# A change to a kernel

A Trainium2 kernel in raw Bass. Each change is traced through the code before it is run; then its result is given, and at the end why.

## The inputs

The reference program's inputs, by name, type and shape:

~~~text
x: float32 [2, 256, 512]
ctx_4096: float32 [2, 512, 512]
mask_BxSxS2_ff0: float32 [2, 256, 512]
g_xattn: float32 [4]
g_ffn: float32 [4]
L0_xattn_x1_scale: float32 [1]
L0_xattn_x1_zp: float32 [1]
L0_xattn_x2_scale: float32 [1]
L0_xattn_x2_zp: float32 [1]
L0_ffn_W_org: float32 [512, 512]
L0_ffn_lora_down: float32 [8, 512, 64]
L0_ffn_lora_up: float32 [8, 64, 512]
L0_ffn_lora_keys: float32 [8, 128]
L0_ffn_Wq: float32 [128, 512]
L1_xattn_Wq: float32 [512, 4096]
L1_xattn_Wk: float32 [512, 1024]
L1_xattn_Wv: float32 [512, 1024]
L1_xattn_Wo: float32 [4096, 512]
L1_xattn_q_norm_w: float32 [128]
L1_xattn_k_norm_w: float32 [128]
L1_ffn_c1_w: float32 [16, 512]
L1_ffn_c2_w: float32 [1792, 16]
L1_ffn_w1: float32 [1792, 512]
L1_ffn_w2t: float32 [1792, 512]
L2_xattn_wq: float32 [512, 4096]
L2_xattn_wk: float32 [512, 1024]
L2_xattn_wv: float32 [512, 1024]
L2_xattn_wo: float32 [4096, 512]
L2_ffn_W: float32 [512, 512]
L2_ffn_b: float32 [512]
L2_ffn_A: float32 [4, 8, 512]
L2_ffn_Bm: float32 [4, 512, 8]
L2_ffn_Wr: float32 [4, 512]
L3_xattn_Wq: float32 [1536, 512]
L3_xattn_Wk: float32 [384, 512]
L3_xattn_Wv: float32 [384, 512]
L3_xattn_Wo: float32 [512, 1536]
L3_ffn_gate_w: float32 [513, 3]
L3_ffn_gate_b: float32 [3]
L3_ffn_w1: float32 [3, 512, 512]
L3_ffn_b1: float32 [3, 512]
L3_ffn_w2: float32 [3, 512, 512]
L3_ffn_b2: float32 [3, 512]
~~~

## The kernel

This version passes the check below. Parts that the changes do not touch are left out, as marked.

~~~python
from contextlib import ExitStack
import numpy as np
import concourse.bass as bass
from concourse import mybir
F32 = mybir.dt.float32
BF16 = mybir.dt.bfloat16
ALU = mybir.AluOpType
ACT = mybir.ActivationFunctionType
AX = mybir.AxisListType
P = 128
D = 512
DC = D // P
# ... lines 13 to 25 left out
class Chain:
    def __init__(self, eng, sem):
        self.eng, self.sem, self.n = eng, sem, 0
    def __call__(self, ins):
        self.n += 1
        ins.then_inc(self.sem, 1)
        self.eng.wait_ge(self.sem, self.n)
# ... lines 33 to 40 left out
        self.xT = [self.sb(f"x_normed_T_{part}", [P, DC, TOK], BF16) for part in ("hi", "lo")]
        self.ctxT = [self.sb(f"context_T_{part}", [P, DC, NB * SC], BF16) for part in ("hi", "lo")]
        self.qkv_raw = self.sb("round_weights", [P, DC * (2 + GROUP) * P])
        self.qkv = [self.sb(f"round_weights_{part}", [P, DC * (2 + GROUP) * P], BF16) for part in ("hi", "lo")]
# ... lines 45 to 60 left out
class LayerNorm:
    def __init__(self, core, turn=True):
        self.c, self.n, self.turns = core, core.norms, core.turns
        core.norms, core.turns = core.norms + 1, core.turns + turn
        if self.n == 0:
            core.ln_sems = [core.sem(f"ln_{s}") for s in (
                "stats_done", "rstd_done", "normed", "turned", "hi_done", "lo_done")]
        self.stats_done, self.rstd_done, self.normed, self.turned, self.hi_done, self.lo_done = core.ln_sems
    def wait_stats(self, eng, k):
        eng.wait_ge(self.stats_done, 2 * NT * self.n + k)
    def wait_rstd(self, eng, k):
        eng.wait_ge(self.rstd_done, 2 * self.n + k)
    def wait_normed(self, eng, k):
        eng.wait_ge(self.normed, NT * self.n + k)
    def wait_turned(self, eng, k):
        eng.wait_ge(self.turned, DC * self.turns + k)
    def wait_hi(self, eng, k):
        eng.wait_ge(self.hi_done, DC * self.turns + k)
    def wait_lo(self, eng, k):
        eng.wait_ge(self.lo_done, DC * self.turns + k)
    def vector_norm(self, dve):
# ... lines 82 to 89 left out
        for t in range(NT):
            dve.tensor_scalar(c.xn[:, t, :], c.x[:, t, :], c.meanvar[:, t, 0:1], c.rstd[:, t:t + 1],
                              ALU.subtract, ALU.mult).then_inc(self.normed, 1)
# ... lines 93 to 98 left out
    def tensor_turn(self, pe):
        c = self.c
        for d in range(DC):
            for t in range(NT):
                if d == 0:
                    self.wait_normed(pe, t + 1)
                last = pe.transpose(c.bank(d, P, at=t * P), c.xn[:, t, d * P:(d + 1) * P], c.ident[:])
            last.then_inc(self.turned, 1)
    def scalar_hi(self, act):
        c = self.c
        for d in range(DC):
            self.wait_turned(act, d + 1)
            act.activation(c.xT[0][:, d, :], c.bank(d), ACT.Copy).then_inc(self.hi_done, 1)
    def vector_lo(self, dve):
        c = self.c
        for d in range(DC):
            self.wait_hi(dve, d + 1)
            dve.tensor_tensor(c.xT[1][:, d, :], c.bank(d), c.xT[0][:, d, :], ALU.subtract)\
               .then_inc(self.lo_done, 1)
    def wait_parts(self, eng):
        self.wait_hi(eng, DC)
        self.wait_lo(eng, DC)
def setup_and_quant_product(nc, core, a):
    c = core
    KT = SC // P
    ln = LayerNorm(c, turn=False)
# ... lines 125 to 132 left out
    with ExitStack() as st:
# ... lines 134 to 150 left out
        with nc.Block() as block:
# ... lines 152 to 159 left out
            def _(pool):
# ... lines 161 to 169 left out
                ln.gpsimd(pool)
                for d in range(DC):
                    pool.wait_ge(ctxT_hi, d + 1)
                    pool.tensor_tensor(c.ctxT[1][:, d, :], ctxT_raw[:, d, :], c.ctxT[0][:, d, :],
                                       ALU.subtract).then_inc(ctxT_lo, 1)
# ... lines 175 to 186 left out
            def _(dve):
                link = Chain(dve, q_chain)
                dve.wait_ge(loaded_x, 16)
                ln.vector_norm(dve)
# ... lines 191 to 196 left out
                for t in range(NT):
                    ln.wait_normed(dve, t + 1)
# ... lines 199 to 245 left out
class Attention:
# ... lines 247 to 251 left out
    def __init__(self, core, tag, gate, heads, hd, latents, w_qkv, norm=False, rope=False, mask=False):
# ... lines 253 to 261 left out
        if norm:
            self.jobs = [("Q0", 0, 0), ("Q1", 1, 0), ("K0", 2, 0), ("K1", 3, 0), ("N", 4, 1), ("R0", 6, 0),
                         ("R1", 6, 1), ("V0", 7, 0), ("V1", 7, 1)]
        elif rope:
            self.jobs = [("K0", 0, 0), ("Q0", 2, 0), ("Q1", 4, 0), ("V0", 6, 0)]
        else:
            self.jobs = [("K0", 0, 0), ("Q0", 1, 0), ("K1", 2, 0), ("Q1", 3, 0), ("V0", 6, 0), ("V1", 7, 0)]
        names = self.names = [j[0] for j in self.jobs]
        self.order = "QKV" if norm else "KQV"
        self.by = {"raw": [n[0] == "V" or (n[0] in "KQ" and not rope) for n in names], "act": [n != "N" for n in names],
# ... lines 272 to 277 left out
        signals = {
            "qkv_loaded": 16 * G, "wo_loaded": 16 * G, "extra_loaded": 16 * (2 * norm + 4 * rope + mask),
            "qkv_hi": 3 * G, "qkv_lo": 3 * G, "wo_hi": 4 * G, "wo_lo": 4 * G,
            "job_made": 2 * G * J, "job_raw": 2 * G * self.total["raw"], "job_act": 2 * G * self.total["act"], "job_dve": 2 * G * self.total["dve"],
# ... lines 282 to 286 left out
        self.before, found = {}, []
# ... lines 288 to 296 left out
    def need(self, eng, sem, g, per, more):
        if isinstance(g, int):
            if per * g + more > 0:
                eng.wait_ge(sem, self.before[sem.name] + per * g + more)
        else:
            assert per + more > 0
            eng.wait_ge(sem, g * per + (more + self.before[sem.name]))
# ... lines 304 to 319 left out
    def raw(self, ahead, j):
        return self.job_sb[(ahead * self.total["raw"] + self.count("raw", j)) % 2]
# ... lines 322 to 328 left out
    def job_cols(self, name):
        return {"K0": (0, SC), "K1": (SC, self.NK), "Q0": (0, 2), "Q1": (2, 4), "R0": (0, SC),
# ... lines 331 to 353 left out
    def wait_bank7(self, pe, g, last):
# ... lines 355 to 361 left out
        if not self.by["raw"][j]:
            self.need(pe, self.job_dve, g, *self.through("dve", ahead, j))
        else:
            self.need(pe, self.job_raw, g, *self.through("raw", ahead, j))
    def pe_job(self, pe, g, ahead, j, name, last7):
        c, b = self.c, ahead % 2
        HD = self.HD
# ... lines 369 to 378 left out
        if name[0] == "K":
            lo, hi = self.job_cols(name)
            src = c.ctxT if name == "K0" else c.xT
            base = b * SC if name == "K0" else b * SQ
# ... lines 383 to 424 left out
    def pe_slot(self, pe, g, s, live):
        c, U = self.c, self.UNITS
        HD = self.HD
# ... lines 428 to 481 left out
    def piece_cols(self, part):
        HD = self.HD
# ... lines 484 to 497 left out
    def act_raw(self, act, g, ahead, j, name):
        if not self.by["raw"][j]:
# ... lines 500 to 505 left out
        lo, hi = self.job_cols(name)
        n, parts = {"K": (hi - lo, self.HD), "Q": (BANK, self.HD), "V": ((hi - lo) * self.HD, P)}[name[0]]
        act.activation(self.raw(ahead, j)[0:parts, 0:n], self.c.bank(self.job_bank(j), n, parts), ACT.Copy).then_inc(self.job_raw, 1)
    def act_job(self, act, g, ahead, j, name):
# ... lines 510 to 522 left out
        else:
            raw = self.raw(ahead, j)
            self.need(act, self.job_raw, g, *self.through("raw", ahead, j))
            if name[0] == "K":
                lo, hi = self.job_cols(name)
                if self.norm:
                    act.activation(self.k_sq[0][:, lo:hi], raw[:, 0:hi - lo], ACT.Square)
                    last = act.activation(self.k_sq[1][:, lo:hi], raw[:, 0:hi - lo], ACT.Square)
                else:
                    last = act.activation(self.kT[b][0][0:HD, lo:hi], raw[0:HD, 0:hi - lo], ACT.Copy)
            elif name[0] == "Q":
                if self.norm:
                    lo, hi = self.job_cols(name)
                    act.activation(self.target(name, b, 0), raw[:], ACT.Copy, scale=self.qw[:, 0:1])
                    act.activation(self.q_sq[0][:, lo * SQ:hi * SQ], raw[:], ACT.Square)
                    last = act.activation(self.q_sq[1][:, lo * SQ:hi * SQ], raw[:], ACT.Square)
                else:
                    last = act.activation(self.target(name, b, 0), raw[0:HD, :], ACT.Copy)
            else:
                lo, hi = self.job_cols(name)
                last = act.activation(self.target(name, b, 0), raw[:, 0:(hi - lo) * HD], ACT.Copy)
        last.then_inc(self.job_act, 1)
    def target(self, name, b, part):
        lo, hi = self.job_cols(name)
# ... lines 547 to 562 left out
    def act_slot(self, act, g, s, live):
        c, U, HD = self.c, self.UNITS, self.HD
        if live:
# ... lines 566 to 568 left out
            E = self.E[s % 4]
# ... lines 570 to 605 left out
    def dve_job(self, dve, g, ahead, j, name, part=None):
# ... lines 607 to 611 left out
        if name == "N":
# ... lines 613 to 622 left out
            last = dve.tensor_tensor(self.r_parts[1][:], self.r[:, 0:self.KB], self.r_parts[0][:], ALU.subtract)
# ... lines 624 to 637 left out
        elif name[0] == "K":
            lo, hi = self.job_cols(name)
            self.need(dve, self.job_raw, g, *self.through("raw", ahead, j))
            self.need(dve, self.job_pool, g, *self.through("pool", ahead - 1, self.names.index("R1")))
            last = dve.tensor_scalar(self.k_raw[:, lo:hi], self.raw(ahead, j)[:, 0:hi - lo], self.kw[:, 0:1], None,
                                     ALU.mult)
        else:
            self.need(dve, self.job_act, g, *act_counts)
            last = dve.scalar_tensor_tensor(self.target(name, b, 1), self.raw(ahead, j)[:], self.qw[:, 0:1],
                                            self.target(name, b, 0), ALU.mult, ALU.subtract)
        last.then_inc(self.job_dve, 1)
    def dve_turned(self, dve, g, s, i):
        U, u = self.UNITS, s - self.LAG
        if self.has(g, U, u):
# ... lines 652 to 655 left out
            dve.tensor_tensor(self.pT[q % 2][1][:, blocks, h * P:(h + 1) * P],
                              self.c.bank(4 + m % 2, self.PER * P).rearrange("p (k q) -> p k q", q=P),
                              self.pT[q % 2][0][:, blocks, h * P:(h + 1) * P],
                              ALU.subtract).then_inc(self.pT_lo, 1)
    def dve_slot(self, dve, g, s, live):
# ... lines 661 to 695 left out
        if (s - self.WO + 1) % 4 == 0 and self.has(g, 4, q):
            self.need(dve, self.o_hi, g, 4, q + 1)
            dve.tensor_tensor(self.oT[q % 2][1][0:HD, :], c.bank(6, BANK, HD), self.oT[q % 2][0][0:HD, :],
                              ALU.subtract).then_inc(self.o_lo, 1)
# ... lines 700 to 713 left out
    def pool_split_qkv(self, pool, g, more, part):
        cols = self.piece_cols(part)
        self.need(pool, self.qkv_hi, g, 3, 3 * more + part + 1)
        pool.tensor_tensor(self.qkv[1][:, :, cols], self.qkv_raw[:, :, cols], self.qkv[0][:, :, cols],
                           ALU.subtract).then_inc(self.qkv_lo, 1)
    def pool_job(self, pool, g, ahead, j, name):
# ... lines 720 to 738 left out
        else:
            lo, hi = self.job_cols(name)
            n, parts = {"K": (hi - lo, HD), "Q": (BANK, HD), "V": ((hi - lo) * HD, P)}[name[0]]
            src = self.raw(ahead, j)[0:parts, 0:n]
        self.need(pool, self.job_act, g, *self.through("act", ahead, j))
        low, high = dst or (self.target(name, b, 1), self.target(name, b, 0))
        pool.tensor_tensor(low, src, high, ALU.subtract).then_inc(self.job_pool, 1)
    def pool_slot(self, pool, g, s, live):
        for j, name, ahead in self.slot_jobs(g, s, 0):
            self.pool_job(pool, g, ahead, j, name)
        if live and 7 <= s < 7 + GROUP:
            h = s - 7
            self.need(pool, self.wo_hi, g, 4, h + 1)
            pool.tensor_tensor(self.wo[1][0:self.HD, h, :], self.wo_raw[0:self.HD, h, :],
                               self.wo[0][0:self.HD, h, :], ALU.subtract).then_inc(self.wo_lo, 1)
# ... lines 754 to 757 left out
    def rounds(self, eng, slot):
        for s in range(self.UNITS):
            slot(eng, 0, s, True)
        with eng.Fori(1, self.G - 1) as g:
            for s in range(self.UNITS):
                slot(eng, g, s, True)
        for s in range(self.UNITS):
            slot(eng, self.G - 1, s, True)
        for s in range(self.LAST):
            slot(eng, self.G, s, False)
# ... lines 768 to 773 left out
            self.act_split_qkv(act, 0, 0, part)
    def first_lo(self, pool):
        for part in range(3):
            self.pool_split_qkv(pool, 0, 0, part)
    def run(self, w_o, extra):
        c, HD, ln = self.c, self.HD, LayerNorm(self.c)
        with ExitStack() as st:
            sb = lambda name, shape, dt=F32: c.sb(f"{self.tag}_{name}", shape, dt, st)
            pair = lambda name, shape: [sb(f"{name}_{p}", shape, BF16) for p in ("hi", "lo")]
            self.wo_raw, self.wo = sb("wo_raw", [P, GROUP, D]), pair("wo", [P, GROUP, D])
            self.kT = [pair(f"kT{b}", [P, self.NK]) for b in range(NB)]
            self.qT = [pair(f"qT{b}", [P, GROUP, SQ]) for b in range(NB)]
            self.v = [pair(f"v{b}", [P, self.KB, HD]) for b in range(NB)]
            self.job_sb = [sb(f"job{i}", [P, BANK]) for i in range(2)]
            self.E = [sb(f"probs{i}", [P, self.NK]) for i in range(4)]
            self.pT = [pair(f"pT{i}", [P, self.KB, GROUP * P]) for i in range(2)]
            self.oT = [pair(f"oT{i}", [P, GROUP * P]) for i in range(2)]
            self.top, self.bias, self.sums, self.recip = (
                sb(n, [P, self.UNITS]) for n in ("score_max", "exp_bias", "exp_sums", "exp_recip"))
            loads = []
            if self.norm:
                self.k_sq, self.q_sq = ([sb(n, [P, w])] + pair(n, [P, w]) for n, w in (
                    ("k_sq", self.NK), ("q_sq", GROUP * SQ)))
                self.k_raw, self.r_parts = sb("k_raw", [P, self.NK]), pair("inv_rms", [P, self.KB])
                self.ms, self.r = sb("mean_sq", [P, self.KB + 8]), sb("inv_rms", [P, self.KB + 8])
                self.q_scale = [sb(f"q_scale{b}", [P, 8]) for b in range(NB)]
                self.q_scale_neg = [sb(f"q_scale_neg{b}", [P, 8]) for b in range(NB)]
                self.qw, self.kw = sb("q_norm_w", [P, 1]), sb("k_norm_w", [P, 1])
                loads = [(self.qw, "qw"), (self.kw, "kw")]
            if self.rope:
                self.rot, self.rot2 = ([sb(f"{n}{i}", [P, BANK]) for i in range(2)] for n in ("rot", "rot_swap"))
                self.k_cos, self.k_sin, self.q_cos, self.q_sin = (
                    sb(n, [P, BANK]) for n in ("k_cos", "k_sin", "q_cos", "q_sin"))
                loads = [(self.k_cos, "k_cos"), (self.k_sin, "k_sin"), (self.q_cos, "q_cos"), (self.q_sin, "q_sin")]
            if self.mask:
                self.mask_sb = sb("mask", [P, NT, self.NK])
                loads.append((self.mask_sb, "mask"))
            WQKV, WO = DC * self.W, GROUP * D
            with c.nc.Block() as block:
                @block.sync
                def _(sp):
                    def load_wo(at):
                        sp.dma_start(self.wo_raw[0:HD].rearrange("p h n -> p (h n)"), w_o[:, at])\
                          .then_inc(self.wo_loaded, 16)
                    for dst, name in loads:
                        sp.dma_start(dst[:], extra[name]).then_inc(self.extra_loaded, 16)
                    self.load_qkv(sp, slice(WQKV, 2 * WQKV))
                    load_wo(slice(0, WO))
                    with sp.Fori(1, self.G - 1) as g:
                        self.need(sp, self.qkv_lo, g, 3, 3)
                        self.load_qkv(sp, bass.ds(g * WQKV + WQKV, WQKV))
                        self.need(sp, self.wo_lo, g, 4, 0)
                        load_wo(bass.ds(g * WO, WO))
                    self.need(sp, self.wo_lo, self.G - 1, 4, 0)
                    load_wo(slice((self.G - 1) * WO, self.G * WO))
                @block.gpsimd
                def _(pool):
                    ln.gpsimd(pool)
                    for j, (name, *_) in enumerate(self.jobs):
                        self.pool_job(pool, 0, 0, j, name)
                    self.rounds(pool, self.pool_slot)
                @block.scalar
                def _(act):
                    ln.scalar_hi(act)
                    if loads:
                        self.need(act, self.extra_loaded, 0, 0, 16 * len(loads))
                    for j, (name, *_) in enumerate(self.jobs):
                        self.act_raw(act, 0, 0, j, name)
                        self.act_job(act, 0, 0, j, name)
                    self.rounds(act, self.act_slot)
                @block.vector
                def _(dve):
                    ln.vector_norm(dve)
                    ln.vector_lo(dve)
                    if loads:
                        self.need(dve, self.extra_loaded, 0, 0, 16 * len(loads))
                    for j, (name, *_) in enumerate(self.jobs):
                        self.dve_job(dve, 0, 0, j, name, 0)
                        if name == "N":
                            self.dve_job(dve, 0, 0, j, name, 1)
# ... lines 854 to 864 stand in the diff
        self.c, self.tag, self.st, self.items = core, tag, st, []
        self.hi_done, self.lo_done = core.sem(f"{tag}_w_hi"), core.sem(f"{tag}_w_lo")
    def add(self, name, shape, raw=None):
        if raw is None:
            raw = self.c.sb(f"{self.tag}_{name}_raw", shape, F32, self.st)
        hi, lo = (self.c.sb(f"{self.tag}_{name}_{p}", shape, BF16, self.st) for p in ("hi", "lo"))
        self.items.append((raw, hi, lo, self.c.sem(f"{self.tag}_{name}_loaded")))
        return raw, [hi, lo]
    def load(self, sp, i, src):
        sp.dma_start(self.items[i][0][:], src).then_inc(self.items[i][3], 16)
    def scalar_hi(self, act, i):
# ... lines 876 to 885 stand in the diff
def lora_experts(nc, core, a, after):
    c, E, R, K = core, 8, 64, 128
    ln = LayerNorm(c)
    S = lambda n: c.sem(f"l0f_{n}")
    small, mean_done, chain_sem, q_done, q_rep, score_done, bias_done, exp_done, coef_done = (S(n) for n in (
        "small_loaded", "mean_done", "chain", "q_done", "q_repeated", "scores_done", "bias_done", "exp_done",
        "coef_done"))
    h_done, h_scaled, h_hi, h_lo, out_done, x_done = (S(n) for n in (
        "h_done", "h_scaled", "h_hi", "h_lo", "out_done", "x_done"))
    with ExitStack() as st:
        w = Pieces(c, "l0f", st)
        _, down = w.add("down", [P, DC, E * R])
        _, worg = w.add("worg", [P, DC, D])
        _, up = w.add("up", [P, E * R // P, D])
        sb = lambda name, shape, dt=F32: c.sb(f"l0f_{name}", shape, dt, st)
        wq, keys = sb("wq", [P, DC, K]), sb("keys", [K, E])
        xm, q_all, coef = sb("x_mean", [P, DC, NB]), sb("q_all", [K, NB, P]), sb("coef", [P, NB, E])
        top, bias, sums, rec = (sb(n, [P, NB]) for n in ("top", "bias", "sums", "recip"))
        rowc = sb("row_coef", [P, NB, E * R // P])
        hf = sb("h_float", [P, E * R // P, TOK])
        hT = [sb(f"h_{p}", [P, E * R // P, TOK], BF16) for p in ("hi", "lo")]
        M = E * R // P
        with nc.Block() as block:
            @block.sync
            def _(sp):
                w.load(sp, 0, a["l0_down"])
                sp.dma_start(wq[:], a["l0_wq"]).then_inc(small, 16)
                sp.dma_start(keys[:], a["l0_keys"]).then_inc(small, 16)
                w.load(sp, 1, a["l0_worg"])
                w.load(sp, 2, a["l0_up"])
                after.first_load(sp)
            @block.gpsimd
            def _(pool):
                ln.gpsimd(pool)
                for i in range(3):
                    w.low(pool, i)
                for m in range(M):
                    pool.wait_ge(h_hi, m + 1)
                    pool.tensor_tensor(hT[1][:, m, :], hf[:, m, :], hT[0][:, m, :], ALU.subtract).then_inc(h_lo, 1)
                after.first_lo(pool)
            @block.scalar
            def _(act):
                w.scalar_hi(act, 0)
                ln.scalar_hi(act)
                for i in (1, 2):
                    w.scalar_hi(act, i)
                for b in range(NB):
                    act.wait_ge(bias_done, 1)
                    act.activation(coef[:, b, :], c.bank(5, E, at=b * E), ACT.Exp, bias=bias[:, b:b + 1],
                                   scale=float(K) ** -0.5, accum_out=sums[:, b:b + 1]).then_inc(exp_done, 1)
                for m in range(M):
                    act.wait_ge(h_scaled, m + 1)
                    act.activation(hT[0][:, m, :], hf[:, m, :], ACT.Copy).then_inc(h_hi, 1)
                after.first_hi(act)
            @block.vector
            def _(dve):
                link = Chain(dve, chain_sem)
                ln.vector_norm(dve)
                ln.vector_lo(dve)
                for d in range(DC):
                    dve.reduce_sum(xm[:, d, :], c.bank(d).rearrange("p (b s) -> p b s", b=NB), AX.X)\
                       .then_inc(mean_done, 1)
                dve.wait_ge(q_done, 1)
                for b in range(NB):
                    dve.tensor_scalar(q_all[:, b, :], c.bank(4, 1, at=b).to_broadcast([K, P]), 1.0 / SQ, None,
                                      ALU.mult).then_inc(q_rep, 1)
                dve.wait_ge(score_done, 1)
                link(dve.reduce_max(top[:], c.bank(5, NB * E).rearrange("p (b e) -> p b e", b=NB), AX.X))
                dve.tensor_scalar(bias[:], top[:], -float(K) ** -0.5, None, ALU.mult).then_inc(bias_done, 1)
                dve.wait_ge(exp_done, NB)
                link(dve.reciprocal(rec[:], sums[:]))
                link(dve.tensor_tensor(coef[:], coef[:], rec[:].unsqueeze(2).to_broadcast([P, NB, E]), ALU.mult))
                dve.tensor_copy(rowc[0:R], coef[0:R, :, 0:E:2]).then_inc(coef_done, 1)
                dve.tensor_copy(rowc[R:P], coef[R:P, :, 1:E:2]).then_inc(coef_done, 1)
                dve.wait_ge(coef_done, 2)
                for m in range(M):
                    dve.wait_ge(h_done, m + 1)
                    for b in range(NB):
                        last = dve.tensor_scalar(hf[:, m, b * SQ:(b + 1) * SQ], c.bank(m, SQ, at=b * SQ),
                                                 rowc[:, b, m:m + 1], None, ALU.mult)
                    last.then_inc(h_scaled, 1)
                for t in range(NT):
                    dve.wait_ge(out_done, t + 1)
                    dve.scalar_tensor_tensor(c.x[:, t, :], c.bank(4 + t), c.gates[:, 1:2], c.x[:, t, :],
                                             ALU.mult, ALU.add).then_inc(x_done, 1)
            @block.tensor
            def _(pe):
                ln.tensor_turn(pe)
                ln.wait_parts(pe)
                pe.wait_ge(mean_done, DC)
                pe.wait_ge(small, 32)
                for d in range(DC):
                    last = pe.matmul(c.bank(4, NB), wq[:, d, :], xm[:, d, :], start=d == 0, stop=d == DC - 1)
                last.then_inc(q_done, 1)
                w.wait(pe, 0)
                for m in range(M):
                    for d in range(DC):
                        last = three(pe, c.bank(m), [v[:, d, m * P:(m + 1) * P] for v in down],
                                     [v[:, d, :] for v in c.xT], d == 0, d == DC - 1)
                    last.then_inc(h_done, 1)
                    if m == 0:
                        pe.wait_ge(q_rep, NB)
                        for b in range(NB):
                            last = pe.matmul(c.bank(5, E, at=b * E), q_all[:, b, :], keys[:], start=True, stop=True)
                        last.then_inc(score_done, 1)
                pe.wait_ge(coef_done, 2)
                w.wait(pe, 1)
                for t in range(NT):
                    for d in range(DC):
                        three(pe, c.bank(4 + t), [v[:, d, t * P:(t + 1) * P] for v in c.xT],
                              [v[:, d, :] for v in worg], d == 0, False)
                w.wait(pe, 2)
                pe.wait_ge(h_lo, M)
                for t in range(NT):
                    for m in range(M):
                        last = three(pe, c.bank(4 + t), [v[:, m, t * P:(t + 1) * P] for v in hT],
                                     [v[:, m, :] for v in up], False, m == M - 1)
                    last.then_inc(out_done, 1)
def sparse_rows(nc, core, a, after):
    c, F, SP_, RANK = core, 1792, 32, 16
    BL, M = F // SP_, F // P
    ln = LayerNorm(c)
    S = lambda n: c.sem(f"l1f_{n}")
    small, zeroed, xf_done, u_done, u_saved, inter_done, chain_sem, eq_done, key_done, mask_done = (S(n) for n in (
        "small_loaded", "zeroed", "x_float_done", "u_done", "u_saved", "inter_done", "chain", "eq_done",
        "key_done", "mask_done"))
    mT_done, h_done, h_saved, h_masked, h_hi, h_lo, out_used, out_done, x_done = (S(n) for n in (
# ... lines 1013 to 1018 stand in the diff
        h_all = w1_raw[:].rearrange("p (m t) -> p m t", t=TOK)
        w2_raw = sb("w2_raw", [P, M // 2, D])
        w2 = [w.add(f"w2_{i}", [P, M // 2, D], w2_raw)[1] for i in range(2)]
        c1, c2 = sb("c1", [P, DC, P]), sb("c2", [P, F])
        u = sb("u", [P, TOK])
        mx, eq, key = sb("block_max", [P, BL]), sb("at_max", [P, BL, SP_], BF16), sb("key", [P, BL, SP_], BF16)
        key_max, rev = sb("key_max", [P, BL], BF16), sb("place_value", [P, SP_])
        mask = sb("chosen", [P, NT, F], BF16)
        hf = [sb(f"h_float{i}", [P, TOK]) for i in range(2)]
        hT = [[sb(f"h{i}_{p}", [P, TOK], BF16) for p in ("hi", "lo")] for i in range(2)]
        inter = c.ps[:, 0:F].rearrange("p (n s) -> p n s", s=SP_)
        with nc.Block() as block:
            @block.sync
            def _(sp):
                sp.wait_ge(zeroed, 2)
                sp.dma_start(c1[:, :, 0:RANK], a["l1_c1"]).then_inc(small, 16)
                sp.dma_start(c2[0:RANK, :], a["l1_c2"]).then_inc(small, 16)
# ... lines 1036 to 1046 stand in the diff
                pool.memset(c2[:], 0.0).then_inc(zeroed, 1)
                ln.gpsimd(pool)
                for i in (0, 2, DC, DC + 1):
                    w.low(pool, i)
                after.first_lo(pool)
                for m in range(M):
                    pool.wait_ge(h_hi, m + 1)
                    pool.tensor_tensor(hT[m % 2][1][:], hf[m % 2][:], hT[m % 2][0][:], ALU.subtract).then_inc(h_lo, 1)
            @block.scalar
            def _(act):
                ln.scalar_hi(act)
                for d in range(DC):
                    ln.wait_lo(act, d + 1)
                    act.activation(c.xn[:, d, :], c.bank(d), ACT.Copy).then_inc(xf_done, 1)
# ... lines 1061 to 1074 stand in the diff
                    if m >= 2:
                        act.wait_ge(out_used, m - 1)
                    act.activation(hT[m % 2][0][:], hf[m % 2][:], ACT.Copy).then_inc(h_hi, 1)
            @block.vector
            def _(dve):
                link = Chain(dve, chain_sem)
# ... lines 1081 to 1087 stand in the diff
                    link(dve.reduce_max(mx[:], inter, AX.X))
                    dve.tensor_tensor(eq[:], inter, mx[:].unsqueeze(2).to_broadcast([P, BL, SP_]),
                                      ALU.is_equal).then_inc(eq_done, 1)
                    dve.wait_ge(eq_done, t + 1)
                    link(dve.tensor_tensor(key[:], eq[:], rev[:].unsqueeze(1).to_broadcast([P, BL, SP_]), ALU.mult))
                    link(dve.reduce_max(key_max[:], key[:], AX.X))
                    dve.tensor_tensor(mask[:, t, :].rearrange("p (n s) -> p n s", s=SP_), key[:],
                                      key_max[:].unsqueeze(2).to_broadcast([P, BL, SP_]), ALU.is_equal)\
                       .then_inc(mask_done, 1)
                for m in range(M):
                    dve.wait_ge(h_saved, m + 1)
                    dve.wait_ge(mT_done, m + 1)
                    if m >= 2:
                        dve.wait_ge(h_lo, m - 1)
                    dve.tensor_tensor(hf[m % 2][:], h_all[:, m, :], c.bank(m % 2), ALU.mult).then_inc(h_masked, 1)
                for t in range(NT):
                    dve.wait_ge(out_done, t + 1)
                    dve.scalar_tensor_tensor(c.x[:, t, :], c.bank(4 + t), c.gates[:, 3:4], c.x[:, t, :],
                                             ALU.mult, ALU.add).then_inc(x_done, 1)
            @block.tensor
            def _(pe):
                ln.tensor_turn(pe)
                pe.wait_ge(small, 48)
                for d in range(DC):
                    pe.wait_ge(xf_done, d + 1)
                    last = pe.matmul(c.bank(4), c1[:, d, :], c.xn[:, d, :], start=d == 0, stop=d == DC - 1)
                last.then_inc(u_done, 1)
                pe.wait_ge(u_saved, 1)
                for t in range(NT):
                    if t:
                        pe.wait_ge(eq_done, t)
                    for n in range(0, F, BANK):
# ... lines 1120 to 1126 stand in the diff
                        for d in range(DC):
                            last = three(pe, c.bank(6 + m % 2), [v[:, m * P:(m + 1) * P] for v in w1[d]],
                                         [v[:, d, :] for v in c.xT], d == 0, d == DC - 1)
                        last.then_inc(h_done, 1)
                def turn_choices(m):
                    if m >= 2:
                        pe.wait_ge(h_masked, m - 1)
                    for t in range(NT):
                        if m == 0:
                            pe.wait_ge(mask_done, t + 1)
                        last = pe.matmul(c.bank(m % 2, P, at=t * P), mask[:, t, m * P:(m + 1) * P], c.ident16[:],
                                         start=True, stop=True)
                    last.then_inc(mT_done, 1)
                pe.wait_ge(eq_done, NT)
# ... lines 1141 to 1151 stand in the diff
                        if m == M - 1:
                            last.then_inc(out_done, 1)
                    if m < M - 1:
                        last.then_inc(out_used, 1)
def gated_lora(nc, core, a, after):
    c, E, R = core, 4, 8
    G = E * R + E
    ln = LayerNorm(c)
    S = lambda n: c.sem(f"l2f_{n}")
    small, zeroed, ga_done, chain_sem, sub_done, exp_done, gp_done, gp_turned, gp_hi, gp_lo, out_done, x_done = (
        S(n) for n in ("small_loaded", "zeroed", "proj_done", "chain", "sub_done", "exp_done", "mix_done",
                       "mix_turned", "mix_hi", "mix_lo", "out_done", "x_done"))
    with ExitStack() as st:
        w = Pieces(c, "l2f", st)
        _, ar = w.add("a_wr", [P, DC, G])
        _, wt = w.add("w", [P, DC, D])
        bm_raw, bm = w.add("bm", [P, D])
        sb = lambda name, shape, dt=F32: c.sb(f"l2f_{name}", shape, dt, st)
        bias = sb("bias", [P, D])
        top, sums = sb("top", [P, NT]), sb("sums", [P, NT])
        e = sb("gate", [P, NT, E])
        gp = sb("mix", [P, NT, P])
        gpT = [sb(f"mix_T_{p}", [P, TOK], BF16) for p in ("hi", "lo")]
        tmp = sb("out", [P, NT, D])
        ga = c.bank(4, NT * G).rearrange("p (t g) -> p t g", t=NT)
        with nc.Block() as block:
            @block.sync
            def _(sp):
                w.load(sp, 0, a["l2_awr"])
                w.load(sp, 1, a["l2_w"])
                sp.wait_ge(zeroed, 2)
                sp.dma_start(bm_raw[0:E * R, :], a["l2_bm"]).then_inc(w.items[2][3], 16)
                sp.dma_start(bias[:], a["l2_b"]).then_inc(small, 16)
                after.first_load(sp)
            @block.gpsimd
            def _(pool):
                pool.memset(gp[:], 0.0).then_inc(zeroed, 1)
                pool.memset(bm_raw[:], 0.0).then_inc(zeroed, 1)
                ln.gpsimd(pool)
                for i in range(3):
                    w.low(pool, i)
                after.first_lo(pool)
            @block.scalar
            def _(act):
                w.scalar_hi(act, 0)
                ln.scalar_hi(act)
                for i in (1, 2):
                    w.scalar_hi(act, i)
                act.wait_ge(sub_done, 1)
                act.activation(e[:], e[:], ACT.Exp).then_inc(exp_done, 1)
                act.wait_ge(gp_turned, 1)
                act.activation(gpT[0][:], c.bank(5), ACT.Copy).then_inc(gp_hi, 1)
                after.first_hi(act)
            @block.vector
            def _(dve):
                link = Chain(dve, chain_sem)
                each = lambda v, n: v[:].unsqueeze(2).to_broadcast([P, NT, n])
                ln.vector_norm(dve)
                ln.vector_lo(dve)
                dve.wait_ge(ga_done, 1)
                link(dve.reduce_max(top[:], ga[:, :, E * R:], AX.X))
                dve.tensor_tensor(e[:], ga[:, :, E * R:], each(top, E), ALU.subtract).then_inc(sub_done, 1)
                dve.wait_ge(exp_done, 1)
                link(dve.reduce_sum(sums[:], e[:], AX.X))
                link(dve.reciprocal(sums[:], sums[:]))
                link(dve.tensor_scalar(sums[:], sums[:], 2.0, None, ALU.mult))
                link(dve.tensor_tensor(e[:], e[:], each(sums, E), ALU.mult))
                dve.wait_ge(zeroed, 1)
                for t in range(NT):
                    dve.tensor_tensor(gp[:, t, 0:E * R].rearrange("p (e r) -> p e r", e=E),
                                      ga[:, t, 0:E * R].rearrange("p (e r) -> p e r", e=E),
                                      e[:, t, :].unsqueeze(2).to_broadcast([P, E, R]), ALU.mult).then_inc(gp_done, 1)
                dve.wait_ge(gp_hi, 1)
                dve.tensor_tensor(gpT[1][:], c.bank(5), gpT[0][:], ALU.subtract).then_inc(gp_lo, 1)
                dve.wait_ge(small, 16)
                for t in range(NT):
                    dve.wait_ge(out_done, t + 1)
                    link(dve.tensor_tensor(tmp[:, t, :], c.bank(t), bias[:], ALU.add))
                    dve.scalar_tensor_tensor(c.x[:, t, :], tmp[:, t, :], c.gates[:, 5:6], c.x[:, t, :],
                                             ALU.mult, ALU.add).then_inc(x_done, 1)
            @block.tensor
            def _(pe):
                ln.tensor_turn(pe)
                ln.wait_parts(pe)
                w.wait(pe, 0)
# ... lines 1237 to 1241 left out
                w.wait(pe, 1)
# ... lines 1243 to 1250 left out
                w.wait(pe, 2)
# ... lines 1252 to 1256 left out
def routed_experts(nc, core, a):
    c, E, M = core, 3, D // P
    VIS = int(SQ * 0.3)
    ln = LayerNorm(c)
    S = lambda n: c.sem(f"l3f_{n}")
    small, sel_done, abs_done, tot_done, gate_made, chain_sem, sub_done, exp_done, pick_done, pick_rep, coef_done = (
        S(n) for n in ("small_loaded", "row0_done", "abs_done", "totals_done", "gate_made", "chain", "sub_done",
                       "exp_done", "picks_done", "picks_repeated", "coef_done"))
    pre_done, act_done, a_hi, a_lo, out_done, x_done = (
        S(n) for n in ("pre_done", "act_done", "act_hi", "act_lo", "out_done", "x_done"))
    with ExitStack() as st:
        w = Pieces(c, "l3f", st)
        w1, w2 = [], []
        for e in range(E):
            w1.append(w.add(f"w1_{e}", [P, DC, D])[1])
            w2.append(w.add(f"w2_{e}", [P, M, D])[1])
# ... lines 1273 to 1275 left out
        b1, b2 = sb("b1", [P, E, M]), sb("b2", [P, E, D])
# ... lines 1277 to 1286 left out
        aT = [[sb(f"act{i}_{p}", [P, M, TOK], BF16) for p in ("hi", "lo")] for i in range(2)]
        tmp = [sb(f"out{i}", [P, D]) for i in range(2)]
        with nc.Block() as block:
            @block.sync
            def _(sp):
                w.load(sp, 6, a["l3_gate_w"])
# ... lines 1293 to 1295 left out
                for i in order:
                    w.load(sp, i, a["l3_w1" if i % 2 == 0 else "l3_w2"][:, i // 2])
            @block.gpsimd
            def _(pool):
# ... lines 1300 to 1302 left out
                ln.gpsimd(pool)
                for n, i in enumerate([6] + order):
                    raw, hi, lo, _ = w.items[i]
                    pool.wait_ge(w.hi_done, n + 1)
                    pool.tensor_tensor(lo[:], raw[:], hi[:], ALU.subtract).then_inc(w.lo_done, 1)
                for n in range(E * M):
                    e, m = n // M, n % M
                    pool.wait_ge(a_hi, n + 1)
                    pool.tensor_tensor(aT[e % 2][1][:, m, :], af[n % 2][:], aT[e % 2][0][:, m, :], ALU.subtract)\
                        .then_inc(a_lo, 1)
            @block.scalar
            def _(act):
                w.scalar_hi(act, 6)
                ln.scalar_hi(act)
                for d in range(DC):
                    ln.wait_lo(act, d + 1)
# ... lines 1319 to 1331 left out
                for n in range(E * M):
                    e, m = n // M, n % M
# ... lines 1334 to 1343 left out
            def _(dve):
# ... lines 1345 to 1353 left out
                ln.vector_norm(dve)
                ln.vector_lo(dve)
# ... lines 1356 to 1371 left out
                dve.tensor_tensor(s[:], s[:], each(t4), ALU.subtract).then_inc(sub_done, 1)
# ... lines 1373 to 1403 left out
            def _(pe):
                def ready(n):
                    pe.wait_ge(w.hi_done, n)
                    pe.wait_ge(w.lo_done, n)
                def up(e):
                    ready(2 + order.index(2 * e))
                    for m in range(M):
                        n = e * M + m
                        if n >= M:
                            pe.wait_ge(act_done, n - M + 1)
# ... lines 1414 to 1417 left out
                def down(e):
                    ready(2 + order.index(2 * e + 1))
                    pe.wait_ge(a_lo, (e + 1) * M)
                    for t in range(NT):
                        if e:
                            pe.wait_ge(x_done, (e - 1) * NT + t + 1)
                        for m in range(M):
                            last = three(pe, c.bank(4 + t), [v[:, m, t * P:(t + 1) * P] for v in aT[e % 2]],
                                         [v[:, m, :] for v in w2[e]], m == 0, m == M - 1)
                        last.then_inc(out_done, 1)
                ln.tensor_turn(pe)
                ln.wait_parts(pe)
# ... lines 1430 to 1488 left out
def lay_out(v):
# ... lines 1490 to 1512 left out
    d["l1_w1"], d["l1_w2"] = columns(v["L1_ffn_w1"].T), columns(v["L1_ffn_w2t"])
# ... lines 1514 to 1536 left out
~~~

## The check

Each version is built for the chip and then run in the instruction-level simulator with its race detector on. The run must end, and the outputs must be finite and agree with the reference within bounds. A version can fail by a data race, a semaphore race, a deadlock, NaN or inf, wrong values, a read of memory that it has not written, or a refusal by the build. The simulator fills memory that was never written with NaN and refuses most reads of bytes that still belong to an earlier tile.

## Change 1, to the kernel above

~~~diff
--- before.py
+++ after.py
@@ -854,11 +854,15 @@
                     self.rounds(dve, self.dve_slot)
                 @block.tensor
                 def _(pe):
-                    ln.tensor_turn(pe)
-                    ln.wait_parts(pe)
+                    if self.names[0] != "K0":
+                        ln.tensor_turn(pe)
+                        ln.wait_parts(pe)
                     for j, (name, *_) in enumerate(self.jobs):
                         before = [i for i in range(j) if self.job_bank(i) == self.job_bank(j)]
                         self.pe_job(pe, 0, 0, j, name, ("job", before[-1], 0) if before else None)
+                        if name == self.names[0] == "K0":
+                            ln.tensor_turn(pe)
+                            ln.wait_parts(pe)
                     self.rounds(pe, self.pe_slot)
 class Pieces:
     def __init__(self, core, tag, st):
@@ -876,10 +880,10 @@
         raw, hi, _, loaded = self.items[i]
         act.wait_ge(loaded, 16)
         act.activation(hi[:], raw[:], ACT.Copy).then_inc(self.hi_done, 1)
-    def low(self, eng, i):
+    def low(self, eng, i, done=None):
         raw, hi, lo, _ = self.items[i]
         eng.wait_ge(self.hi_done, i + 1)
-        eng.tensor_tensor(lo[:], raw[:], hi[:], ALU.subtract).then_inc(self.lo_done, 1)
+        eng.tensor_tensor(lo[:], raw[:], hi[:], ALU.subtract).then_inc(done or self.lo_done, 1)
     def wait(self, pe, i):
         pe.wait_ge(self.hi_done, i + 1)
         pe.wait_ge(self.lo_done, i + 1)
@@ -1013,6 +1017,7 @@
         "mask_turned", "h_done", "h_saved", "h_masked", "h_hi", "h_lo", "out_used", "out_done", "x_done"))
     with ExitStack() as st:
         w = Pieces(c, "l1f", st)
+        lo_by_vector = S("w_lo_by_vector")
         sb = lambda name, shape, dt=F32: c.sb(f"l1f_{name}", shape, dt, st)
         w1_raw = sb("w1_raw", [P, DC * F])
         w1 = [w.add(f"w1_{d}", [P, F], w1_raw[:, d * F:(d + 1) * F])[1] for d in range(DC)]
@@ -1036,11 +1041,10 @@
                 sp.dma_start(rev[:], a["place_value"]).then_inc(small, 16)
                 for d in range(DC):
                     w.load(sp, d, a["l1_w1"][:, d, :])
+                w.load(sp, DC, a["l1_w2"][:, 0:M // 2, :])
                 after.first_load(sp)
-                for i in range(2):
-                    if i:
-                        sp.wait_ge(w.lo_done, DC + 1)
-                    w.load(sp, DC + i, a["l1_w2"][:, i * M // 2:(i + 1) * M // 2, :])
+                sp.wait_ge(w.lo_done, 3)
+                w.load(sp, DC + 1, a["l1_w2"][:, M // 2:M, :])
             @block.gpsimd
             def _(pool):
                 pool.memset(c1[:], 0.0).then_inc(zeroed, 1)
@@ -1061,14 +1065,14 @@
                 w.scalar_hi(act, 0)
                 act.wait_ge(u_done, 1)
                 act.activation(u[:], c.bank(4), ACT.Copy).then_inc(u_saved, 1)
-                for i in range(1, DC):
+                for i in range(1, DC + 1):
                     w.scalar_hi(act, i)
                 for m in range(M):
                     act.wait_ge(h_done, m + 1)
                     act.activation(h_all[:, m, :], c.bank(6 + m % 2), ACT.Relu).then_inc(h_saved, 1)
-                    if m in (2, 4):
-                        w.scalar_hi(act, DC + m // 2 - 1)
-                    if m == 6:
+                    if m == 7:
+                        w.scalar_hi(act, DC + 1)
+                    if m == 9:
                         after.first_hi(act)
                 for m in range(M):
                     act.wait_ge(h_masked, m + 1)
@@ -1081,7 +1085,7 @@
                 ln.vector_norm(dve)
                 ln.vector_lo(dve)
                 for i in (1, 3):
-                    w.low(dve, i)
+                    w.low(dve, i, lo_by_vector)
                 dve.wait_ge(small, 48)
                 for t in range(NT):
                     dve.wait_ge(inter_done, t + 1)
@@ -1120,7 +1124,8 @@
                         last = pe.matmul(c.ps[:, n:min(n + BANK, F)], u[:, t * P:(t + 1) * P],
                                          c2[:, n:min(n + BANK, F)], start=True, stop=True)
                     last.then_inc(inter_done, 1)
-                    w.wait(pe, DC - 1)
+                    pe.wait_ge(w.lo_done, 2)
+                    pe.wait_ge(lo_by_vector, 2)
                     for m in range(max(4 * t - 2, 0), 4 * t + 2):
                         if m >= 2:
                             pe.wait_ge(h_saved, m - 1)
@@ -1141,11 +1146,13 @@
                 turn_choices(0)
                 turn_choices(1)
                 pe.wait_ge(h_saved, M)
-                w.wait(pe, DC + 1)
+                pe.wait_ge(w.lo_done, 3)
                 for m in range(M):
                     if m + 2 < M:
                         turn_choices(m + 2)
                     pe.wait_ge(h_lo, m + 1)
+                    if m == M // 2:
+                        pe.wait_ge(w.lo_done, 4)
                     for t in range(NT):
                         last = three(pe, c.bank(4 + t), [v[:, t * P:(t + 1) * P] for v in hT[m % 2]],
                                      [v[:, m % (M // 2), :] for v in w2[m // (M // 2)]], m == 0, m == M - 1)
~~~

### Trace

1. The diff, hunk by hunk.
 - `Attention.run`, tensor block: when `self.names[0]` is "K0", the first `pe_job` comes before `ln.tensor_turn` and `ln.wait_parts`. It touches the K0 job bank, `turned`, `hi_done`, `lo_done`, `xT` and banks 0 to 3.
 - `Pieces.low`: optional `done` semaphore.
 - `sparse_rows`: new semaphore `lo_by_vector`.
 - SP: the first half of w2 (item 4) is loaded before `after.first_load`; item 5 waits `lo_done` 3 instead of 5.
 - ScalarE: `scalar_hi` for items 1 to 4 comes before the h loop, item 5 after m == 7, and `first_hi` after m == 9.
 - VectorE: lows of items 1 and 3 increment `lo_by_vector`.
 - TensorE: waits `lo_done` 2 and `lo_by_vector` 2 before the w1 products, `lo_done` 3 before the w2 loop, and `lo_done` 4 at m == 7.

2. Attention, operands of the early job. In `pe_job`, `src = c.ctxT if name == "K0" else c.xT`, so K0 does not read `xT`. `ctxT` is written in the setup block (ScalarE and GpSimd), an earlier block. The weights come from `first_hi` and `first_lo` of the previous phase, which increment `qkv_hi` and `qkv_lo`. K1, Q0 and V1 come after `wait_parts`, and names are unique, so `name == self.names[0] == "K0"` is true once, at j = 0. The norm variant starts with Q0 and keeps the old order.

3. Does the turn overwrite the K0 product? `tensor_turn` writes `c.bank(d, P, at=t * P)` for d = 0..3, and ScalarE runs `ln.scalar_hi(act)` before `act_raw` of K0, so the product must survive the whole turn. Its bank is `self.job_bank(j)`, whose body is left out. The printed lines give a hint: `wait_bank7` guards job banks, `dve_turned` uses banks 4 and 5, and the output uses bank 6. The K0 job's bank therefore looks to be 7, outside 0 to 3. No printed line puts K0 in banks 0 to 3. The point stays a residual risk rather than a finding.

4. Can the moved job hang? For j = 0 `before` is empty, so `last7` is None and no wait for a bank release is asked for. ScalarE waits `turned`, which TensorE raises after K0. The K0 job would hang only if it needed ScalarE or VectorE from this block. Its inputs are from earlier phases; lines 369 to 378 are left out. `normed` comes from VectorE in `vector_norm`, which does not wait for TensorE in the printed part. `job_made` is still incremented in job order, and `turned` still gets four increments. No cycle is seen.

5. `low` with `done or self.lo_done`: the two-argument calls leave `done` at None, so `lora_experts` and `gated_lora` keep `lo_done`. In `sparse_rows`, `S` is defined before `lo_by_vector = S("w_lo_by_vector")`, and the name is new. One semaphore is added; the total is not formable from the printed lines.

6. Counts of the split semaphores. Pool runs lows 0, 2, 4, 5, so `lo_done` goes 1, 2, 3, 4. VectorE runs lows 1, 3, so `lo_by_vector` goes 1, 2. Each semaphore now has one incrementing engine. `lo_done` 2 means items 0 and 2, 3 adds item 4, and 4 adds item 5. Is any wait for the old total left? `w.wait(pe, DC - 1)` and `w.wait(pe, DC + 1)` are both replaced, and SP's `DC + 1` became 3. None is left in this function.

7. The removed `hi_done` waits on TensorE. Products of w1 read hi and lo of all four items. Low 3 on VectorE waits `hi_done` 4, and ScalarE alone increments it in order 0, 1, 2, 3. `lo_by_vector` 2 therefore carries all four hi parts. For w2, low 4 waits `hi_done` 5 and low 5 waits `hi_done` 6, so `lo_done` 3 and 4 carry the hi parts too. The order is transitive and complete.

8. Reuse of `w2_raw`. Item 4 goes into fresh memory before `first_load`. ScalarE reads it in `scalar_hi(act, 4)` (`hi_done` 5), then Pool reads it in low 4 (`lo_done` 3). SP waits `lo_done` 3 before loading item 5, so both readers are finished. ScalarE reads item 5 after its own loaded semaphore reaches 16, and only that DMA increments it. The Trainium skill's DMA page says the full 16 means all data landed.

9. `h_all` aliases `w1_raw`. ScalarE writes `h_all[:, 0, :]` after `h_done` 1, and TensorE raised that after `lo_done` 2 and `lo_by_vector` 2. All lows of `w1_raw` are done by then, and step 7 covers the hi reads. Could `scalar_hi` of item 4 now before the loop interfere? It touches `w2_raw` and w2[0] only.

10. Hang check of the h loop, NT = 4, M = 14. TensorE makes m 0..1 at t = 0, 2..5 at t = 1, 6..9 at t = 2 and 10..13 at t = 3. ScalarE before the loop waits the load of item 4, which SP issues with only `zeroed` before it among the printed waits. Pool then does low 4 with no wait beyond `hi_done` 5, and SP loads item 5. After m = 7, ScalarE waits that load; nothing in that chain needs `h_saved` above 8. TensorE stalls at most on `h_saved`, then resumes. After m = 9, `first_hi` needs the qkv load that SP issued earlier. Pool's low 5 precedes `first_lo`, which needs `first_hi`, and both are reached before `h_hi`. No cycle.

11. The late waits. At m = 0, `lo_done` 3 covers w2[0], used for m // 7 = 0, i.e. m 0..6. At m = 7 the loop waits `lo_done` 4 before the first use of w2[1]; m = 13 is covered as well. Item 5's hi is issued before `h_saved` 14, so this wait is satisfiable. `h_lo` m + 1 is still waited each trip. Banks 0, 1, 4 to 7 keep their users: `turn_choices` and its `h_masked` waits are untouched, and products to banks 4 to 7 still follow `eq_done` 4 and `h_saved` 14.

12. `first_hi` now comes later, at m == 9. It writes the qkv parts, whose last readers are in the previous attention block, and Pool's `first_lo` follows `qkv_hi`. The SP loads in the next block wait on their own counts. Closed.

13. Weighing. Every split count matches its waits, the shared raw buffers are freed in order, and no cycle appears. The riskiest new access is the K0 product living in its bank through the turn. The bank names in the printed lines point away from banks 0 to 3, though the deciding body is left out. A failure there would give wrong values or a hang. For the access that is fully visible, the second load into `w2_raw`, `sp.wait_ge(w.lo_done, 3)` closes it. The forecast is a pass.

Verdict before the run: it passes the check (chance of passing: 84 in 100).

### Result

The version passed the check.

## Why change 1 passed

A near version failed with a semaphore race:

~~~text
SemaphoreRace: Pool (I-5596) increments semaphore 193:l1f_w_lo from 4 to 5 and is not ordered after PE (I-5910)'s wait for it >= 4, which can be met by DVE (I-5766) (incremented it to 2), DVE (I-5768) (incremented it to 4) and also by DVE (I-5766) (incremented it to 2) and this update: on hardware the wait may pass after either.
~~~

From that version to this one:

~~~diff
--- before.py
+++ after.py
@@ -881,8 +881,8 @@
         act.wait_ge(loaded, 16)
         act.activation(hi[:], raw[:], ACT.Copy).then_inc(self.hi_done, 1)
-    def low(self, eng, i):
+    def low(self, eng, i, done=None):
         raw, hi, lo, _ = self.items[i]
         eng.wait_ge(self.hi_done, i + 1)
-        eng.tensor_tensor(lo[:], raw[:], hi[:], ALU.subtract).then_inc(self.lo_done, 1)
+        eng.tensor_tensor(lo[:], raw[:], hi[:], ALU.subtract).then_inc(done or self.lo_done, 1)
     def wait(self, pe, i):
         pe.wait_ge(self.hi_done, i + 1)
@@ -1018,4 +1018,5 @@
     with ExitStack() as st:
         w = Pieces(c, "l1f", st)
+        lo_by_vector = S("w_lo_by_vector")
         sb = lambda name, shape, dt=F32: c.sb(f"l1f_{name}", shape, dt, st)
         w1_raw = sb("w1_raw", [P, DC * F])
@@ -1043,5 +1044,5 @@
                 w.load(sp, DC, a["l1_w2"][:, 0:M // 2, :])
                 after.first_load(sp)
-                sp.wait_ge(w.lo_done, DC + 1)
+                sp.wait_ge(w.lo_done, 3)
                 w.load(sp, DC + 1, a["l1_w2"][:, M // 2:M, :])
             @block.gpsimd
@@ -1085,5 +1086,5 @@
                 ln.vector_lo(dve)
                 for i in (1, 3):
-                    w.low(dve, i)
+                    w.low(dve, i, lo_by_vector)
                 dve.wait_ge(small, 48)
                 for t in range(NT):
@@ -1124,5 +1125,6 @@
                                          c2[:, n:min(n + BANK, F)], start=True, stop=True)
                     last.then_inc(inter_done, 1)
-                    w.wait(pe, DC - 1)
+                    pe.wait_ge(w.lo_done, 2)
+                    pe.wait_ge(lo_by_vector, 2)
                     for m in range(max(4 * t - 2, 0), 4 * t + 2):
                         if m >= 2:
@@ -1145,9 +1147,11 @@
                 turn_choices(1)
                 pe.wait_ge(h_saved, M)
-                w.wait(pe, DC + 1)
+                pe.wait_ge(w.lo_done, 3)
                 for m in range(M):
                     if m + 2 < M:
                         turn_choices(m + 2)
                     pe.wait_ge(h_lo, m + 1)
+                    if m == M // 2:
+                        pe.wait_ge(w.lo_done, 4)
                     for t in range(NT):
                         last = three(pe, c.bank(4 + t), [v[:, t * P:(t + 1) * P] for v in hT[m % 2]],
~~~

The weak place is TensorE's gate before the w1 products. In the near version Pool (items 0, 2, 4, 5) and VectorE (items 1, 3) both incremented `lo_done`, and TensorE waited for 4. Item 4 is now converted before the h loop, so its low needs only `hi_done` 5. Pool's three increments plus VectorE's item 1 also make 4, while `w1[3]`'s low part may be unwritten.

The message names that wait and Pool's increment from 4 to 5, likely item 4's low. The deciding rule comes from the message: a wait must not be satisfiable by different sets of increments. Wrong data from it on a chip is possible, but not run.

In the original kernel, `if m in (2, 4):` put item 4's conversion after the third `h_saved`. That followed TensorE's gates at t = 0 and t = 1, so the value 4 could only mean items 0 to 3.

Now `w.low(dve, i, lo_by_vector)` gives each semaphore one incrementing engine. `lo_done` 2 means items 0 and 2, and `lo_by_vector` 2 means items 1 and 3. Pool's further increments cannot stand in for a missing low. The values 3 and 4 then mean items 4 and 5; SP's wait for 3 holds the reload of `w2_raw` until item 4 has been read.

The trace in hindsight. Step 6 decided it, with step 7 carrying the high parts and step 8 the reuse of `w2_raw`; step 6 did not spell out how a mixed count of 4 could hide a missing low. Step 11's "products to banks 4 to 7 still follow `eq_done` 4 and `h_saved` 14" holds for the w2 products alone, which go to banks 4 to 7; the w1 products go to banks 6 and 7 inside the t loop, guarded by `h_saved` m - 1 from m = 2. Step 12 is false at "The SP loads in the next block wait on their own counts": the opening `load_wo(slice(0, WO))` and the `extra` loads there have no wait of their own before them in the printed lines. Steps 2, 3, 4 and 12 lean on left-out lines, step 3 on a guess about `job_bank`. The pass settles the early K0 job and the hang doubts for the simulated run.

To carry over. When a change moves one engine's increment ahead of another engine's wait on a shared semaphore, list the sets of increments that can reach the waited value, and check that there is only one and that it includes all the data the wait protects.
